# First version of a two-layer ReLU autoencoder kernel in raw Bass: split-fp32r matmuls, streamed weights, hand-written semaphores on four engine streams

A Trainium2 kernel in raw Bass, reviewed for correctness before it was run.

## The reference

~~~python
import numpy as np
import jax
import jax.numpy as jnp
def _softmax(x, axis=-1):
    return jax.nn.softmax(x, axis=axis)
def _gelu(x):
    return jax.nn.gelu(x, approximate=True)
def _silu(x):
    return jax.nn.silu(x)
def _sigmoid(x):
    return jax.nn.sigmoid(x)
def _layernorm(x, axis=-1, eps=1e-05):
    m = jnp.mean(x, axis=axis, keepdims=True)
    v = jnp.var(x, axis=axis, keepdims=True)
    return (x - m) / jnp.sqrt(v + eps)
def _scatter_add(tgt, idx, src, axis=0):
    return tgt.at[idx].add(src)
def _segment_sum(src, seg, n):
    return jax.ops.segment_sum(src, seg, n)
kernel_name = 'mk_rec_standalone_d1_rec_r8_7edb0b'
def setup_inputs(seed: int=0):
    np.random.seed(seed)
    _w = jnp.asarray
    def _rec_inputs():
        import jax
        import jax.numpy as jnp
        _rk = jax.random.key(seed)
        r_x = -0.000520686 + 1.00062 * jax.random.normal(jax.random.fold_in(_rk, 1), (512, 2, 1024), jnp.float32)
        return r_x
    r_x = _rec_inputs()
    def _L0_rec_setup():
        import jax, jax.numpy as jnp
        import numpy as np
        B, L, D, F = (1024, 2, 1024, 4096)
        key = jax.random.key(seed)
        k1, k2, k3 = jax.random.split(key, 3)
        scale = 1.0 / np.sqrt(D)
        x = jax.random.normal(k1, (B, L, D), dtype=jnp.float32)
        W_enc = jax.random.normal(k2, (L, D, F), dtype=jnp.float32) * scale
        b_enc = jnp.zeros((F,), dtype=jnp.float32)
        W_dec = jax.random.normal(k3, (L, F, D), dtype=jnp.float32) * scale
        b_dec = jnp.zeros((L, D), dtype=jnp.float32)
        return {'x': x, 'W_enc': W_enc, 'b_enc': b_enc, 'W_dec': W_dec, 'b_dec': b_dec}
    _L0_rec_all = _L0_rec_setup()
    _L0_rec_in = {k: v for k, v in _L0_rec_all.items() if k in ('W_enc', 'b_enc', 'W_dec', 'b_dec')}
    del _L0_rec_all
    return {'r_x': r_x, 'L0_rec_W_enc': _L0_rec_in['W_enc'], 'L0_rec_b_enc': _L0_rec_in['b_enc'], 'L0_rec_W_dec': _L0_rec_in['W_dec'], 'L0_rec_b_dec': _L0_rec_in['b_dec']}
def reference(r_x, L0_rec_W_enc, L0_rec_b_enc, L0_rec_W_dec, L0_rec_b_dec):
    import jax
    import jax.numpy as jnp
    def _L0_rec_ref(x, W_enc, b_enc, W_dec, b_dec):
        import jax, jax.numpy as jnp
        import numpy as np
        B, L, D, F = (1024, 2, 1024, 4096)
        f = jax.nn.relu(jnp.einsum('bld,ldf->bf', x, W_enc) + b_enc)
        x_hat = jnp.einsum('bf,lfd->bld', f, W_dec) + b_dec
        return x_hat
    y = _L0_rec_ref(r_x, L0_rec_W_enc, L0_rec_b_enc, L0_rec_W_dec, L0_rec_b_dec)
    return y
_drawn_inputs = setup_inputs
def setup_inputs(seed=0):
    import zlib
    import numpy as np
    out = dict(_drawn_inputs(seed))
    spreads = {'L0_rec_b_enc': (0.0, 0.1), 'L0_rec_b_dec': (0.0, 0.1)}
    factors = {}
    for name, (base, spread) in spreads.items():
        noise = np.random.default_rng([zlib.crc32(name.encode()), seed]).standard_normal(out[name].shape)
        drawn = base * np.exp(spread * noise) if base else spread * noise
        out[name] = jnp.asarray(drawn.astype(out[name].dtype))
    for name, factor in factors.items():
        out[name] = (out[name] * factor).astype(out[name].dtype)
    return out
~~~

## The kernel

A first version; none has passed the check yet.

The kernel computes relu(x·W_enc + b_enc)·W_dec + b_dec with features on the partitions and the batch of 512 on the free axis, so that each output tile fills one PSUM bank and the bias is a per-partition scalar. Every fp32 operand is split into an fp32r high part on ScalarE and an fp32r remainder on VectorE. TensorE adds the products hi·hi, hi·lo and lo·hi, to come near fp32 accuracy at the fp32r rate. Weights stream through an eight-slot raw ring and four-slot split rings, with ScalarE running three chunks ahead so that PSUM drains overlap the next pass.

~~~python
from contextlib import ExitStack
import concourse.bass as bass
from concourse import mybir
def autoencoder_kernel(nc, xT, w_enc, b_enc, w_dec, b_dec, outT):
    F32 = mybir.dt.float32
    F32R = mybir.dt.float32r
    ACT = mybir.ActivationFunctionType
    ALU = mybir.AluOpType
    P = 128
    K, B = xT.shape
    LAYERS, F, D = w_dec.shape
    BANKS = 8
    W = BANKS * P
    ENC_K, DEC_K = K // P, F // P
    ENC_PASSES, DEC_PASSES = F // W, LAYERS * D // W
    assert D == W and B == 512
    ENC_CHUNKS = ENC_PASSES * ENC_K
    SPLIT = 4
    RAW = 8
    AHEAD = SPLIT - 1
    assert ENC_K % RAW == 0 and DEC_K % RAW == 0 and RAW % SPLIT == 0
    ENC_ROUNDS, DEC_ROUNDS = ENC_K // RAW, DEC_K // RAW
    DEC_FIRST = ENC_PASSES * ENC_ROUNDS
    w_enc = w_enc.rearrange("l d f -> (l d) f")
    with ExitStack() as ctx:
        def sbuf(name, shape, dt=F32):
            return ctx.enter_context(nc.sbuf_tensor(name, shape, dt))
        def sem(name):
            return ctx.enter_context(nc.semaphore(name))
        x_sb = sbuf("x_sb", [P, ENC_K, B])
        f_sb = sbuf("f_sb", [P, DEC_K, B])
        w_raw = sbuf("w_raw", [P, RAW, W])
        w_hi = sbuf("w_hi", [P, SPLIT, W], F32R)
        w_lo = sbuf("w_lo", [P, SPLIT, W], F32R)
        v_hi = sbuf("v_hi", [P, SPLIT, B], F32R)
        v_lo = sbuf("v_lo", [P, SPLIT, B], F32R)
        out_sb = sbuf("out_sb", [P, BANKS, B])
        b_enc_sb = sbuf("b_enc_sb", [P, DEC_K])
        b_dec_sb = sbuf("b_dec_sb", [P, DEC_PASSES * BANKS])
        sums = ctx.enter_context(nc.psum_tensor("sums", [P, BANKS, B], F32))
        w_loaded = [sem(f"w_loaded{s}") for s in range(RAW)]
        x_loaded = [sem(f"x_loaded{j}") for j in range(ENC_K)]
        bias_loaded = sem("bias_loaded")
        hi_done = sem("hi_done")
        lo_done = sem("lo_done")
        tile_multiplied = sem("tile_multiplied")
        bank_drained = sem("bank_drained")
        stored = [sem(f"stored{m}") for m in range(BANKS)]
        block = ctx.enter_context(nc.Block())
        @block.sync
        def _(sp):
            def load_w(src, rounds, j):
                if type(rounds) is not int or rounds * RAW + j >= RAW:
                    sp.wait_ge(lo_done, rounds * RAW + (j - RAW + 1))
                sp.dma_start(w_raw[:, j % RAW, :], src).then_inc(w_loaded[j % RAW], 16)
            def store(h):
                for m in range(BANKS):
                    sp.wait_ge(bank_drained, (ENC_PASSES + h) * BANKS + m + 1)
                    row = (h * BANKS + m) * P
                    sp.dma_start(outT[row:row + P, :], out_sb[:, m, :]).then_inc(stored[m], 16)
            for j in range(ENC_K):
                sp.dma_start(x_sb[:, j, :], xT[j * P:(j + 1) * P, :]).then_inc(x_loaded[j], 16)
                load_w(w_enc[j * P:(j + 1) * P, 0:W], 0, j)
            sp.dma_start(b_enc_sb[:], b_enc).then_inc(bias_loaded, 16)
            sp.dma_start(b_dec_sb[:], b_dec).then_inc(bias_loaded, 16)
            with sp.Fori(1, ENC_PASSES) as g:
                for j in range(ENC_K):
                    load_w(w_enc[j * P:(j + 1) * P, bass.ds(g * W, W)], g * ENC_ROUNDS, j)
            for h in range(DEC_PASSES):
                first = DEC_FIRST + h * DEC_ROUNDS
                for j in range(RAW):
                    load_w(w_dec[h, j * P:(j + 1) * P, :], first, j)
                if h > 0:
                    store(h - 1)
                with sp.Fori(1, DEC_ROUNDS) as r:
                    for j in range(RAW):
                        load_w(w_dec[h, bass.ds(r * (RAW * P) + j * P, P), :], r + first, j)
            store(DEC_PASSES - 1)
            for m in range(BANKS):
                sp.wait_ge(stored[m], DEC_PASSES * 16)
        @block.scalar
        def _(act):
            def hi(v, rounds, j):
                act.wait_ge(w_loaded[j % RAW], (rounds + (j // RAW + 1)) * 16)
                if type(rounds) is not int or rounds * RAW + j >= SPLIT:
                    act.wait_ge(tile_multiplied, rounds * (RAW * BANKS) + (j + 1 - SPLIT) * BANKS)
                nc.scalar.copy(v_hi[:, j % SPLIT, :], v)
                nc.scalar.copy(w_hi[:, j % SPLIT, :], w_raw[:, j % RAW, :]).then_inc(hi_done, 1)
            def hi_x(rounds, j):
                act.wait_ge(x_loaded[j], 16)
                hi(x_sb[:, j, :], rounds, j)
            def drain_encoder(g, rounds):
                for m in range(BANKS):
                    act.wait_ge(tile_multiplied, rounds * (RAW * BANKS) + (m + 1 - BANKS))
                    tile = g * BANKS + m
                    nc.scalar.activation(f_sb[:, bass.ds(tile, 1), :], sums[:, m:m + 1, :], ACT.Relu,
                                         bias=b_enc_sb[:, bass.ds(tile, 1)]).then_inc(bank_drained, 1)
            def drain_decoder(h):
                rounds = DEC_FIRST + (h + 1) * DEC_ROUNDS
                for m in range(BANKS):
                    act.wait_ge(tile_multiplied, rounds * (RAW * BANKS) + (m + 1 - BANKS))
                    if h > 0:
                        act.wait_ge(stored[m], h * 16)
                    tile = h * BANKS + m
                    nc.scalar.activation(out_sb[:, m, :], sums[:, m, :], ACT.Identity,
                                         bias=b_dec_sb[:, tile:tile + 1]).then_inc(bank_drained, 1)
            for j in range(AHEAD):
                hi_x(0, j)
            act.wait_ge(bias_loaded, 32)
            with act.Fori(0, ENC_PASSES - 1) as g:
                for j in range(AHEAD, ENC_K):
                    hi_x(g * ENC_ROUNDS, j)
                for j in range(AHEAD):
                    hi_x((g + 1) * ENC_ROUNDS, j)
                drain_encoder(g, (g + 1) * ENC_ROUNDS)
            for j in range(AHEAD, ENC_K):
                hi_x((ENC_PASSES - 1) * ENC_ROUNDS, j)
            act.wait_ge(bank_drained, (ENC_PASSES - 1) * BANKS)
            for j in range(AHEAD):
                hi(f_sb[:, j, :], DEC_FIRST, j)
            drain_encoder(ENC_PASSES - 1, DEC_FIRST)
            act.wait_ge(bank_drained, ENC_PASSES * BANKS)
            for h in range(DEC_PASSES):
                first = DEC_FIRST + h * DEC_ROUNDS
                for j in range(AHEAD, RAW):
                    hi(f_sb[:, j, :], first, j)
                with act.Fori(1, DEC_ROUNDS) as r:
                    for j in range(RAW):
                        hi(f_sb[:, bass.ds(r * RAW + j, 1), :], r + first, j)
                if h + 1 < DEC_PASSES:
                    for j in range(AHEAD):
                        hi(f_sb[:, j, :], first + DEC_ROUNDS, j)
                drain_decoder(h)
        @block.vector
        def _(dve):
            def lo(v, rounds, j):
                dve.wait_ge(hi_done, rounds * RAW + (j + 1))
                nc.vector.tensor_tensor(v_lo[:, j % SPLIT, :], v, v_hi[:, j % SPLIT, :].bitcast(F32),
                                        ALU.subtract)
                nc.vector.tensor_tensor(w_lo[:, j % SPLIT, :], w_raw[:, j % RAW, :],
                                        w_hi[:, j % SPLIT, :].bitcast(F32),
                                        ALU.subtract).then_inc(lo_done, 1)
            with dve.Fori(0, ENC_PASSES) as g:
                for j in range(ENC_K):
                    lo(x_sb[:, j, :], g * ENC_ROUNDS, j)
            for h in range(DEC_PASSES):
                first = DEC_FIRST + h * DEC_ROUNDS
                with dve.Fori(0, DEC_ROUNDS) as r:
                    for j in range(RAW):
                        lo(f_sb[:, bass.ds(r * RAW + j, 1), :], r + first, j)
        @block.tensor
        def _(pe):
            def multiply(rounds, j, start=False, stop=False, drained=None):
                pe.wait_ge(hi_done, rounds * RAW + (j + 1))
                pe.wait_ge(lo_done, rounds * RAW + (j + 1))
                s = j % SPLIT
                for m in range(BANKS):
                    if drained is not None:
                        pe.wait_ge(bank_drained, drained + (m + 1))
                    cols = slice(m * P, (m + 1) * P)
                    out = sums[:, m, :]
                    nc.tensor.matmul(out, w_hi[:, s, cols], v_hi[:, s, :], start=start, stop=False)
                    nc.tensor.matmul(out, w_hi[:, s, cols], v_lo[:, s, :], start=False, stop=False)
                    nc.tensor.matmul(out, w_lo[:, s, cols], v_hi[:, s, :], start=False,
                                     stop=stop).then_inc(tile_multiplied, 1)
            multiply(0, 0, start=True)
            with pe.Fori(0, ENC_PASSES) as g:
                for j in range(1, ENC_K):
                    multiply(g * ENC_ROUNDS, j, stop=j == ENC_K - 1)
                multiply((g + 1) * ENC_ROUNDS, 0, start=True, drained=g * BANKS)
            for h in range(DEC_PASSES):
                first = DEC_FIRST + h * DEC_ROUNDS
                if h > 0:
                    multiply(first, 0, start=True, drained=(ENC_PASSES + h - 1) * BANKS)
                for j in range(1, RAW):
                    multiply(first, j)
                with pe.Fori(1, DEC_ROUNDS - 1) as r:
                    for j in range(RAW):
                        multiply(r + first, j)
                for j in range(RAW):
                    multiply(first + DEC_ROUNDS - 1, j, stop=j == RAW - 1)
def kernel(r_x, L0_rec_W_enc, L0_rec_b_enc, L0_rec_W_dec, L0_rec_b_dec):
    import numpy as np
    import concourse.bacc as bacc
    from concourse.bass_utils import run_bass_kernel_spmd
    x, w_enc, b_enc, w_dec, b_dec = (np.asarray(a) for a in (
        r_x, L0_rec_W_enc, L0_rec_b_enc, L0_rec_W_dec, L0_rec_b_dec))
    batch, layers, width = x.shape
    arrays = {
        "xT": np.ascontiguousarray(x.reshape(batch, layers * width).T),
        "w_enc": np.ascontiguousarray(w_enc),
        "b_enc": np.ascontiguousarray(b_enc.reshape(-1, 128).T),
        "w_dec": np.ascontiguousarray(w_dec),
        "b_dec": np.ascontiguousarray(b_dec.reshape(-1, 128).T),
    }
    nc = bacc.Bacc("TRN2", target_bir_lowering=False, num_devices=1)
    args = [nc.dram_tensor(name, a.shape, mybir.dt.from_np(a.dtype), kind="ExternalInput").ap()
            for name, a in arrays.items()]
    out = nc.dram_tensor("outT", (layers * width, batch), mybir.dt.float32, kind="ExternalOutput").ap()
    autoencoder_kernel(nc, *args, out)
    result = run_bass_kernel_spmd(nc, [arrays], core_ids=[0])
    outT = result.results[0]["outT"]
    return np.ascontiguousarray(outT.T).reshape(batch, layers, width)
~~~

## The check

The check is the build for the chip, then a run in the instruction-level simulator with its race detector on. The run must end, and the outputs must be finite and agree with the reference within bounds. The ways it can end:

A. it passes
B. a data race: two accesses to the same memory (SBUF, PSUM or DRAM) that nothing orders, a PSUM bank conflict among them
C. a semaphore race: a wait that different increments can meet, or an increment or clear that is not ordered with a wait and can change what the wait sees
D. deadlock or hang: instructions wait on each other for ever, whether the build finds the cycle, the simulator stops, or the run times out
E. NaN or inf turns up in an output or on the way
F. wrong values: finite, but they differ from the reference by more than the check allows
G. a read of memory that was never written or still holds another tile's data, or an access out of bounds
H. the build refuses the kernel: no space, an operand or instruction that the hardware rules do not allow, or a check of the builder such as low-precision accumulation
I. the chip stops the program with an error

## The review, before the run

Sizes: K=2048, ENC_K=16, DEC_K=32, ENC_PASSES=4, DEC_PASSES=2, ENC_ROUNDS=2, DEC_ROUNDS=4, DEC_FIRST=8. Chunk number c is `rounds * RAW + j`.

**Start-up order (least trust).** SP issues, in program order, sixteen pairs of x and weight loads and only then the two bias loads that increment `bias_loaded`. From j=8 on, `load_w` first executes `sp.wait_ge(lo_done, rounds * RAW + (j - RAW + 1))`. That is lo_done ≥ 1 at j=8, ≥ 2 at j=9, ≥ 3 at j=10, ≥ 4 at j=11, and ≥ 8 at j=15.

ScalarE runs `for j in range(AHEAD): hi_x(0, j)`, which is chunks 0, 1 and 2, and then stops at `act.wait_ge(bias_loaded, 32)`.
- hi_done is then 3.
- VectorE completes lo for chunks 0 to 2, so lo_done is 3, and waits for hi_done ≥ 4.
- TensorE multiplies chunks 0 to 2 and waits for hi_done ≥ 4.
- SP passes j=8, 9 and 10 and blocks at j=11 on lo_done ≥ 4.

The bias DMAs sit behind that wait on the same in-order stream. ScalarE needs bias_loaded, SP needs lo_done ≥ 4, VectorE needs hi_done ≥ 4, and only ScalarE can raise hi_done. No other instruction increments `bias_loaded`, so the cycle is closed. The eight-slot raw ring cannot cover sixteen loads ahead of the bias. Loading the biases before the loop, or waiting for them just before the first drain, would remove the cycle.

**w_raw.** Loading chunk c waits for lo of chunk c-8. That lo waited for hi of the same chunk, so both readers are finished. Each `w_loaded[s]` has one DMA in flight, and its threshold `(rounds + j//RAW + 1) * 16` equals (c//8+1)·16. Safe.

**w_hi, v_hi, w_lo, v_lo.** hi(c) waits for tile_multiplied ≥ 8(c-3), so chunk c-4 is consumed. TensorE waited for lo_done, so VectorE has finished its reads too. lo(c) follows hi(c). The v_hi copy carries no increment but precedes the incrementing w_hi copy on the same in-order engine. Safe.

**PSUM.** There are eight banks with one tile each. The drain of bank m waits for the last chunk's count, 8·16(g+1)-8+m+1. The next `start=True` on that bank waits for bank_drained ≥ drained+m+1. The trip g=3 issues decoder chunk 64 with drained=24, and h=1 uses 32. Both are right. `start` clears only its own bank.

**f_sb.** ScalarE waits on `bank_drained` at 24 before reading tiles 0 to 2, and at 32 before the rest. VectorE is ordered through hi_done. Safe.

**out_sb.** The h=1 drain waits for stored ≥ 16, and the final wait of 32 matches two stores per bank. SP loads the first eight chunks of h=1 before it waits to store h=0, so that later part does not block.

**Space.** The large SBUF buffers total 192 KiB per partition, plus 192 bytes of bias. The Trainium skill's SBUF page gives about 208 KiB usable. PSUM is exactly full, and 37 semaphores are used.

**Layouts and numerics.** Bias columns match tiles `g * BANKS + m` and `h * BANKS + m`, and outT rows are (l d). The omitted lo·lo product is negligible. All operands are written before they are read.

**Build doubt.** `f_sb[:, bass.ds(r * RAW + j, 1), :]` is [128, 1, 512] against `v_hi[:, j % SPLIT, :]`, which is [128, 512]. The drain keeps the unit axis on both sides, but this copy does not. A strict shape check would refuse it before anything runs. The element counts agree, so this is a lesser risk.

A: 2%, B: 3%, C: 1%, D: 86%, E: 0.5%, F: 1%, G: 0.5%, H: 5%, I: 1%.

Forecast: D.

## The result

The version deadlocked.

~~~text
DeadlockException: Deadlock detected!
simulate(): machine quiescent with 7 timeline(s) still parked — deadlock:
  core 0 I-1243: parked on SemWait { wait: SyncWait { sync_type: semaphore, id: 125, ant_name: Some("hi_done"), wait_mode: sem_ge_reg, wait_value: None, wait_reg: Some("DVE_tmp_1240") }, receive_overhead_ns: 7 }
  core 0 I-1244: parked on DeviceAcquire { device: Engine { engine: DVE, component: WAIT_STAGE }, role: OTHER, parts: DeviceParts { mask: 65535, mode: 0 } }
  core 0 I-1246: parked on DeviceAcquire { device: Engine { engine: DVE, component: WAIT_STAGE }, role: OTHER, parts: DeviceParts { mask: 65535, mode: 0 } }
  core 0 I-1633: parked on SemWait { wait: SyncWait { sync_type: semaphore, id: 125, ant_name: Some("hi_done"), wait_mode: sem_ge_reg, wait_value: None, wait_reg: Some("PE_tmp_1630") }, receive_overhead_ns: 12 }
  core 0 I-3353: parked on SemWait { wait: SyncWait { sync_type: semaphore, id: 96, ant_name: Some("barrier_Pool_Activation_PE_DVE_SP_gather"), wait_mode: sem_ge_imm, wait_value: Some(4), wait_reg: None }, receive_overhead_ns: 8 }
  core 0 I-513: parked on SemWait { wait: SyncWait { sync_type: semaphore, id: 124, ant_name: Some("bias_loaded"), wait_mode: sem_ge_imm, wait_value: Some(32), wait_reg: None }, receive_overhead_ns: 4 }
  core 0 I-79: parked on SemWait { wait: SyncWait { sync_type: semaphore, id: 126, ant_name: Some("lo_done"), wait_mode: sem_ge_imm, wait_value: Some(4), wait_reg: None }, receive_overhead_ns: 0 }
  Core 0: ACT waits for SP, SP waits for DVE, DVE waits for ACT.
  The program has branches, so an instruction said to be still to come may never run.
  Core 0: ACT is stuck at I-513 (RegisterMove, just after kernel.py:88): bias_loaded (Sem124) is 0 and must be >= 32. SP I-92 (DMACopy, kernel.py:64) would add 16, but comes 9 instructions after I-79, where SP is stuck; 1 more instruction would add to it.
  Core 0: SP is stuck at I-79 (DMACopy, kernel.py:55): lo_done (Sem126) is 3 and must be >= 4. DVE I-1229 (TensorTensor, kernel.py:140) adds 1 on each pass of its loop, and DVE is stuck in that loop at I-1243; 31 more instructions would add to it.
  Core 0: DVE is stuck at I-1243 (TensorTensor, kernel.py:138): hi_done (Sem125) is 3 and must be >= 4. ACT I-529 (TensorCopy, kernel.py:88) would add 1, but comes 6 instructions after I-513, where ACT is stuck; 60 more instructions would add to it.
[cut]
~~~

## The repair

A later version passed the same check. Against the failing version:

~~~diff
--- before.py
+++ after.py
@@ -90,6 +90,7 @@
                 act.wait_ge(x_loaded[j], 16)
                 hi(x_sb[:, j, :], rounds, j)
             def drain_encoder(g, rounds):
+                act.wait_ge(bias_loaded, 32)
                 for m in range(BANKS):
                     act.wait_ge(tile_multiplied, rounds * (RAW * BANKS) + (m + 1 - BANKS))
                     tile = g * BANKS + m
@@ -106,7 +107,6 @@
                                          bias=b_dec_sb[:, tile:tile + 1]).then_inc(bank_drained, 1)
             for j in range(AHEAD):
                 hi_x(0, j)
-            act.wait_ge(bias_loaded, 32)
             with act.Fori(0, ENC_PASSES - 1) as g:
                 for j in range(AHEAD, ENC_K):
                     hi_x(g * ENC_ROUNDS, j)
~~~

## Which parts matter

Each of these was run through the same check:

- only the part of the repair at lines 93 to 93 (from `for m in range(BANKS):`) of the failing version: deadlocked, as before
- only the part of the repair at lines 109 to 109 (from `act.wait_ge(bias_loaded, 32)`) of the failing version: passed the check

## Why

The fault is a cycle of waits at start-up between SP, ScalarE and VectorE, each of which runs its stream in order. Chunk c below is `rounds * RAW + j`.

**SP, code order.** The first loop issues sixteen pairs of x and weight loads. From j=8 `load_w` first executes `sp.wait_ge(lo_done, rounds * RAW + (j - RAW + 1))`: 1 at j=8, 4 at j=11, 8 at j=15. The two DMAs that increment `bias_loaded` come after this loop.

**ScalarE, code order.** `for j in range(AHEAD): hi_x(0, j)` splits chunks 0 to 2. Then comes `act.wait_ge(bias_loaded, 32)`, and only after it the loop that splits chunk 3.

**VectorE, code order.** `lo` for chunk 3 waits for hi_done ≥ 4 and only then raises lo_done to 4.

ScalarE therefore leaves hi_done at 3 and VectorE leaves lo_done at 3. SP passes j=8, 9 and 10 and stops at j=11. ScalarE waits for SP's bias loads, SP waits for VectorE's fourth lo, and VectorE waits for ScalarE's fourth hi. Nothing else increments any of the three semaphores.

The message gives the same counts. `bias_loaded` is 0 and must be at least 32, `lo_done` is 3 and must be at least 4, and `hi_done` is 3 and must be at least 4. It places SP I-92 "9 instructions after I-79". That fits a stop at the j=11 weight load: four more pairs for j=12 to 15 make eight DMAs, and the ninth is the first bias load. TensorE's parked wait on `hi_done` is a consequence, since it too needs chunk 3. The parked barrier wait is probably one as well, but the printed text does not trace it.

**The repair.** Deleting the early `act.wait_ge(bias_loaded, 32)` is the cure: that part alone passed. ScalarE then goes on to chunk 3. The raw data of chunks 3 to 7 need no `lo_done` wait to load, so hi_done and lo_done climb, SP passes j=11 to 15 and the bias loads are issued. The deadlock itself is gone, not hidden.

The added wait in `drain_encoder` does not break the cycle: alone it deadlocked as before. Its job is to guard the bias read, because after the deletion nothing else waits for `bias_loaded`. It cannot close a new cycle at the first drain. That drain follows hi for chunks 16 to 18, whose weight loads SP issues after the bias loads.

**Is the added wait needed?** The check does not require it, since the run without it passed. What the race detector credited there is not shown. One ordering can be read from the code. Before the first drain, hi for chunk 16 waits for `w_loaded[0]` ≥ 48, and that load follows both bias loads on SP. The Trainium skill's DMA page says a semaphore increment lands only after every earlier write of the same SDMA engine. By that page's rule for 128-partition transfers, all three loads use sixteen engines.

This protection is incidental. It depends on transfer shapes and on issue order, and the page's general rule is to wait on the DMA's own semaphore. Keeping the wait before the drain is therefore the sounder form. It also covers `b_dec_sb`, because the count of 32 takes both loads and the decoder drains come later.

Issuing the bias loads before the sixteen pairs should remove the cycle as well; not run.

## On a chip

The chip would hang too: by the code, the three in-order streams wait on counts that only one another can raise, whatever the timing. The Trainium skill's page on debugging hangs lists unsatisfiable semaphore waits as a cause of kernel hangs; no run on a chip is shown.

## The review in hindsight

The review named the cycle and chose the right letter. The deciding step was to read SP's stream as one ordered list and put numbers on its guard: "SP passes j=8, 9 and 10 and blocks at j=11 on lo_done ≥ 4." Set against "hi_done is then 3" on ScalarE, this closes the loop, and all three counts came back in the message. It then checked that no other instruction increments `bias_loaded`, which rules out a way out.

It also offered two repairs. Waiting just before the first drain is where the passing version puts the wait. Loading the biases before the loop was not run.

Its build doubt about `[128, 1, 512]` against `[128, 512]` is closed by the result. The failing version built and reached the simulator, and the repaired one passed with those copies unchanged. The review had ranked it as a lesser risk, so it did no harm.

No real flaw shows in the steps that led to the forecast.

## What to carry to other kernels

When a stream issues loads through a ring, count how many it can issue before its first blocking wait, and look at what is queued behind that point. Here eight raw slots and three chunks of lead stopped SP at the twelfth weight load, with the bias loads still to come. Put a wait for a small side load just before the first instruction that reads it on each engine that does, not ahead of work that frees the ring, and check that nothing it still holds back is needed for that load to be issued. When moving such a wait, keep it in front of the read: removing it passed here, but then the read rests on the order of other transfers.
